# A change to a kernel

A Trainium2 kernel in Tile for eight cores. Each change is traced through the code before it is run; then its result is given, and at the end why.

## The inputs

From the reference program:

~~~python
kernel_name = 'mk_seq_postln_d2_jaxref_r8_2f73bf'
~~~

The reference program's inputs, by name, type and shape, before any split over the cores:

~~~text
L0_attn_x: bfloat16 [4, 1024, 128]
L0_attn_w_qkv: bfloat16 [128, 384]
L0_attn_b_qkv: bfloat16 [384]
L0_attn_w_proj: bfloat16 [128, 128]
L0_attn_b_proj: bfloat16 [128]
L0_ffn_Wr: bfloat16 [128, 8]
L0_ffn_br: bfloat16 [8]
L0_ffn_W1: bfloat16 [8, 128, 512]
L0_ffn_b1: bfloat16 [8, 512]
L0_ffn_W2: bfloat16 [8, 512, 128]
L0_ffn_b2: bfloat16 [8, 128]
L1_attn_Wq: bfloat16 [128, 128]
L1_attn_bq: bfloat16 [128]
L1_attn_Wk: bfloat16 [128, 128]
L1_attn_bk: bfloat16 [128]
L1_attn_Wv: bfloat16 [128, 128]
L1_attn_bv: bfloat16 [128]
L1_attn_Wo: bfloat16 [128, 128]
L1_attn_bo: bfloat16 [128]
L1_ffn_router_w: bfloat16 [32, 128]
L1_ffn_router_bias: bfloat16 [32]
L1_ffn_gate_w: bfloat16 [32, 128, 128]
L1_ffn_up_w: bfloat16 [32, 128, 128]
L1_ffn_down_w: bfloat16 [32, 128, 128]
L1_ffn_sgate_w: bfloat16 [512, 128]
L1_ffn_sup_w: bfloat16 [512, 128]
L1_ffn_sdown_w: bfloat16 [128, 512]
~~~

## The kernel

This version passes the check below. Parts that the changes do not touch are left out, as marked.

~~~python
import math
from itertools import chain
import ml_dtypes
import numpy as np
from concourse import bass, mybir
from concourse.kernels.custom_comms.mesh import (
    tile_mesh_allgather_device,
    tile_mesh_alltoall_device,
)
A = mybir.ActivationFunctionType
Op = mybir.AluOpType
BF = mybir.dt.bfloat16
F32 = mybir.dt.float32
X = mybir.AxisListType.X
GROUPS = [list(range(8))]
NT = 512
CAP = 615
BFN = ml_dtypes.bfloat16
BIG = float(np.float32(3.0e38).astype(BFN))
LIMIT = 70.0
def input_shard_spec():
    eight = ("core_a", "core_b", "hbm")
    return {
        "L0_attn_x": (("core_a", "core_b"), None, None),
        "L1_ffn_gate_w": (eight, None, None),
        "L1_ffn_up_w": (eight, None, None),
        "L1_ffn_down_w": (eight, None, None),
    }
def _split3(v):
    parts = []
    r = np.float64(v)
    for _ in range(3):
        p = np.float64(np.float32(r).astype(BFN))
        parts.append(p)
        r = r - p
    return parts
def _consts():
    p = np.arange(128)
# ... lines 39 to 68 left out
    pk[2] = n % 64
    pq = pk.copy()
    for i in range(7):
        pk[3 + i] = (n % 128) // 16 == i + 1
# ... lines 73 to 81 left out
    small[0, 128:] = np.tile(np.repeat([1.0, 0.0], 128), 2)
# ... lines 83 to 100 left out
    def pack(d, dt):
        offs, o, arrs = {}, 0, []
        for k, v in d.items():
            offs[k] = (o, v.shape[1])
            o += v.shape[1]
            arrs.append(v)
        return np.concatenate(arrs, 1).astype(dt), offs
    return pack(cb, BFN), pack(cf, np.float32), rows, cm, small, top
def kernel(tc, ins, outs):
    nc = tc.nc
# ... lines 111 to 118 left out
    PS = bass.MemoryType.PSUM
    with tc.tile_pool(name="w", bufs=1) as wp, tc.tile_pool(name="s", bufs=1) as sp:
        x_all = wp.tile([128, 2, 4, 128], BF, name="x_all")
        xin = ins["L0_attn_x"][:, :, :].rearrange("o (h i c r t) d -> (o c) i r h (t d)", h=2, i=4, c=2, r=32, t=2)
        cb = wp.tile([128, cb_np.shape[1]], BF, name="cb")
        nc.scalar.dma_start(out=cb[:], in_=cb_d[:, :])
        for c in range(2):
            for i in range(4):
                eng = nc.sync if i % 2 == 0 else nc.scalar
                eng.dma_start(
                    out=x_all[32 * i : 32 * i + 32, c].rearrange("p (h t) d -> p h (t d)", t=2), in_=xin[c, i]
                )
        wqkv = wp.tile([128, 384], BF, name="wqkv")
        nc.sync.dma_start(out=wqkv[:], in_=ins["L0_attn_w_qkv"][:, :])
        bb = wp.tile([2, 640], BF, name="bb")
        bqd = ins["L0_attn_b_qkv"][:].rearrange("(o n) -> o n", o=1)
        nc.gpsimd.dma_start(
            out=bb[0:1, 128:640].rearrange("p (v n) -> p v n", v=2),
            in_=bqd[:, 128:384].unsqueeze(1).to_broadcast([1, 2, 256]),
        )
        nc.gpsimd.dma_start(out=bb[1:2, :], in_=small_d[0:1, :])
        nc.gpsimd.dma_start(out=bb[0:1, 0:128], in_=bqd[:, 0:128])
        e8 = wp.tile([3, 128], BF, name="e8")
        nc.gpsimd.dma_start(out=e8[:], in_=small_d[1:4, 0:128])
        nc.scalar.preload_act_table_set("natural_log_exp_and_others")
        pid_v = nc.vector.partition_id()
        par_v = pid_v % 2
        bat_v = pid_v // 2
        wpr = wp.tile([128, 128], BF, name="wpr")
        nc.sync.dma_start(out=wpr[:], in_=ins["L0_attn_w_proj"][:, :])
        rowb = wp.tile([1, 1024], BF, name="rowb")
        def row(name, off, n):
            nc.gpsimd.dma_start(out=rowb[:, off : off + n], in_=ins[name][:].rearrange("(o n) -> o n", o=1))
            return rowb[0:1, off : off + n]
        bpr = row("L0_attn_b_proj", 0, 128)
        br = row("L0_ffn_br", 128, 8)
        wr = wp.tile([128, 8], BF, name="wr")
        nc.gpsimd.dma_start(out=wr[:], in_=ins["L0_ffn_Wr"][:, :])
        cf = wp.tile([128, cf_np.shape[1]], F32, name="cf")
        nc.sync.dma_start(out=cf[:], in_=cf_d[:, :])
        w12 = wp.tile([128, 2, 8, 512], BF, name="w12", tag="w12")
        w1 = w12[:, 0]
        w2 = w12[:, 1].rearrange("p e (c d) -> p e c d", c=4)
        b1 = wp.tile([128, 8, 4], BF, name="b1")
        nc.gpsimd.dma_start(out=b1[:], in_=ins["L0_ffn_b1"][:, :].rearrange("e (p c) -> p e c", c=4))
        b2 = wp.tile([128, 8, 128], BF, name="b2")
        nc.gpsimd.dma_start(
            out=b2[:], in_=ins["L0_ffn_b2"][:, :].rearrange("(o e) d -> o e d", o=1).to_broadcast([128, 8, 128])
        )
# ... lines 168 to 172 left out
        wat = wp.tile([128, 4, 128], BF, name="wat")
# ... lines 174 to 180 left out
        bqk = wp.tile([128, 2], BF, name="bqk")
        for i, nm in enumerate(("bq", "bk")):
            nc.gpsimd.dma_start(out=bqk[:, i : i + 1], in_=ins["L1_attn_" + nm][:].rearrange("(p o) -> p o", o=1))
        rows = wp.tile([128, rows_np.shape[1]], BF, name="rows")
        nc.gpsimd.memset(rows[:], 0.0)
        nc.gpsimd.dma_start(out=rows[0:10, :], in_=rows_d[:, :])
        cm = wp.tile([128, 128], BF, name="cm")
        nc.gpsimd.dma_start(out=cm[:], in_=cm_d[:, :])
        top = wp.tile([48, 512], BF, name="top")
        nc.gpsimd.dma_start(out=top[:], in_=top_d[:, :])
        rw1 = wp.tile([32, 128], BF, name="rw1")
        nc.gpsimd.dma_start(out=rw1[:], in_=ins["L1_ffn_router_w"][:, :])
        raw = wp.tile([128, 24, 128], BF, name="raw")
        for k, nm in enumerate(("gate", "up", "down")):
# ... lines 195 to 202 left out
        wt1 = wp.tile([128, 3, 4, 128], BF, name="wt1")
        wt = wp.tile([128, 8, 3, 4, 128], BF, name="wt")
        ws = wp.tile([128, 3, 4, 128], BF, name="ws")
        zz = wp.tile([128, 512], BF, name="zz")
        nc.vector.memset(zz[:], 0.0)
        ones = wp.tile([3, 512], BF, name="ones")
        nc.vector.memset(ones[:], 1.0)
        neg1 = wp.tile([128, 1], F32, name="neg1")
        nc.vector.memset(neg1[:], -1.0)
        epst = wp.tile([128, 1], F32, name="epst")
        nc.vector.memset(epst[:], 1e-5)
        onec = wp.tile([128, 1], BF, name="onec")
        nc.vector.memset(onec[:], 1.0)
        def cbs(k, rows=128):
            o, n = cbo[k]
            return cb[0:rows, o : o + n]
        def cfs(k, rows=128):
            o, n = cfo[k]
            return cf[0:rows, o : o + n]
        ident = cbs("ident")
        ones1 = ones[0:1, 0:128]
        def ln_nb(stt):
            mv, rs, nb = stt
            nc.vector.scalar_tensor_tensor(nb[:], mv[:, :, 0], -1.0, rs[:], Op.mult, Op.mult)
        def ln_stats(xs, tag, later=False):
            T = 2 * len(xs)
            st = sp.tile([128, T, 6], F32, name="st" + tag)
            mv = sp.tile([128, T, 2], F32, name="mv" + tag)
            rs = sp.tile([128, T], F32, name="rs" + tag)
            nb = sp.tile([128, T], F32, name="nb" + tag)
            for t in range(T):
                nc.vector.bn_stats(st[:, t, :], xs[t // 2][:, t % 2, :])
            for t in range(T):
                nc.vector.bn_aggr(mv[:, t, :], st[:, t, :])
            nc.scalar.activation(rs[:], mv[:, :, 1], A.Ln, bias=epst[:])
            nc.scalar.activation(rs[:], rs[:], A.Exp, scale=-0.5)
            if not later:
                ln_nb((mv, rs, nb))
            return mv, rs, nb
        def norm_v(dst, src, stt, t):
            mv, rs, nb = stt
            nc.vector.tensor_scalar(dst, src, mv[:, t, 0:1], rs[:, t : t + 1], Op.subtract, Op.mult)
        def norm_a(dst, src, stt, t):
            mv, rs, nb = stt
            nc.scalar.activation(dst, src, A.Identity, bias=nb[:, t : t + 1], scale=rs[:, t : t + 1])
        def layernorm(xs, tag):
            T = 2 * len(xs)
            stt = ln_stats(xs, tag)
            xf = sp.tile([128, T, 128], F32, name="xf" + tag)
            xh = sp.tile([128, T, 128], BF, name="xh" + tag)
            xl = sp.tile([128, T, 128], BF, name="xl" + tag)
            H = T // 2
            for i in range(H):
                for t in (2 * i, 2 * i + 1):
                    norm_a(xh[:, t, :], xs[i][:, t % 2, :], stt, t)
                h = H - 1 - i
                for t in (2 * h, 2 * h + 1):
                    norm_v(xf[:, t, :], xs[h][:, t % 2, :], stt, t)
            for h in reversed(range(T // 2)):
                ts = slice(2 * h, 2 * h + 2)
                nc.vector.tensor_tensor(xl[:, ts, :], xf[:, ts, :], xh[:, ts, :], Op.subtract)
            return xh, xl
        def flat(x):
            return x.rearrange("p t n -> p (t n)")
        s0 = tc.alloc_tile_pool(name="l0", bufs=1)
        pp_ = tc.alloc_tile_pool(name="psP", bufs=1, space=PS)
        pa = tc.alloc_tile_pool(name="psA", bufs=2, space=PS)
        pc = tc.alloc_tile_pool(name="psC", bufs=2, space=PS)
        nbt = [0]
        def bt(shape, dt, name):
            nbt[0] += 1
            return pp_.tile(shape, dt, name=name, tag=f"pv{nbt[0] % 2}")
# ... lines 275 to 278 left out
        def spin(pool, tag, n):
            pz = pool.tile([128, 512], F32, name="pz", tag=tag)
            for _ in range(n):
                nc.tensor.matmul(pz[:], lhsT=zz[:, 0:128], rhs=zz[:], start=True, stop=True)
        spin(pc, "pe", 8)
        xT = s0.tile([128, 2, 512], BF, name="xT")
        for c in range(2):
            pt = pa.tile([128, 512], BF, name="pt", tag="a")
            for t in range(4):
                nc.tensor.transpose(pt[:, 128 * t : 128 * t + 128], x_all[:, c, t, :], ident)
            if c == 0:
                nc.vector.tensor_copy(xT[:, c, :], pt[:])
            else:
                nc.scalar.copy(xT[:, c, :], pt[:])
        xoT = sp.tile([128, 512], BF, name="xoT")
        nc.vector.tensor_copy(xoT[:], xT[:, bass.ds(par_v, 1), :].rearrange("p o n -> p (o n)"))
        kf = s0.tile([128, 8, 128], BF, name="kf")
        va = s0.tile([128, 8, 128], BF, name="va")
        ek = s0.tile([128, 8, 128], BF, name="ek")
        for u in range(4):
            if u < 2:
                pk = bt([128, 2, 256], F32, "pk")
            else:
                pk = pc.tile([128, 2, 256], F32, name="pk", tag="ph")
# ... lines 303 to 314 left out
            if u % 2 == 0:
                nc.vector.tensor_copy(va[:, us, :], pk[:, :, 128:256])
            else:
                nc.scalar.copy(va[:, us, :], pk[:, :, 128:256])
        qf = s0.tile([128, 512], BF, name="qf")
        eq = s0.tile([128, 512], BF, name="eq")
        pq = pa.tile([128, 512], F32, name="pq", tag="a")
# ... lines 322 to 325 left out
        pkv = pa.tile([128, 132], F32, name="pkv", tag="a")
        for k in range(8):
            nc.tensor.matmul(pkv[:, 0:128], lhsT=va[:, k, :], rhs=kf[:, k, :], start=(k == 0), stop=(k == 7))
        for k in range(8):
            nc.tensor.matmul(pkv[:, 128:129], lhsT=kf[:, k, :], rhs=onec[:], start=(k == 0), stop=(k == 7))
        ksb = s0.tile([128, 128], BF, name="ksb")
        kvb = s0.tile([128, 128], BF, name="kvb")
        ksc = sp.tile([128, 1], F32, name="ksc")
        nc.vector.tensor_copy(ksc[:], pkv[:, 128:129])
        nc.vector.tensor_scalar(ksb[:], cbs("bd"), ksc[:], None, Op.mult)
        nc.vector.tensor_tensor(kvb[:], pkv[:, 0:128], cbs("bd"), Op.mult)
        py1 = [pc.tile([128, 2, 128], F32, name="py1", tag="pe") for _ in range(2)]
        for h in range(2):
            nc.tensor.matmul(
                flat(py1[h][:]), lhsT=ones1, rhs=bpr.unsqueeze(1).to_broadcast([1, 2, 128]), start=True, stop=False,
                skip_group_check=True,
            )
            for v in range(2):
                t = 2 * h + v
                nc.tensor.matmul(
                    py1[h][:, v, :], lhsT=xoT[:, 128 * t : 128 * t + 128], rhs=ident, start=False, stop=False,
                    skip_group_check=True,
                )
        pden = bt([128, 512], F32, "pden")
        nc.tensor.matmul(pden[:], lhsT=e8[:], rhs=ones[:], start=True, stop=False)
        nc.tensor.matmul(pden[:], lhsT=ksb[:], rhs=qf[:], start=False, stop=True)
        pkw = pa.tile([128, 128], F32, name="pkw", tag="a")
        nc.tensor.matmul(pkw[:], lhsT=kvb[:], rhs=wpr[:], start=True, stop=True)
        kvw = s0.tile([128, 128], BF, name="kvw")
        qn = s0.tile([128, 512], BF, name="qn")
        rden = s0.tile([128, 512], F32, name="rden")
        nc.vector.tensor_copy(kvw[:], pkw[:])
        for i in range(2):
            cs = slice(256 * i, 256 * i + 256)
            nc.scalar.activation(rden[:, cs], pden[:, cs], A.Ln)
            nc.scalar.activation(rden[:, cs], rden[:, cs], A.Exp, scale=-1.0)
            nc.vector.tensor_tensor(qn[:, cs], qf[:, cs], rden[:, cs], Op.mult)
            for t in (2 * i, 2 * i + 1):
                nc.tensor.matmul(
                    py1[i][:, t % 2, :], lhsT=qn[:, 128 * t : 128 * t + 128], rhs=kvw[:], start=False, stop=True,
                    skip_group_check=True,
                )
        wparts = [
            (wt1[:].rearrange("p a e n -> p (a e n)")[:, 0:1024], 0, 8),
            (wt1[:].rearrange("p a e n -> p (a e n)")[:, 1024:1536], 8, 4),
            (ws[:].rearrange("p a e n -> p (a e n)")[:, 0:1024], 12, 8),
            (ws[:].rearrange("p a e n -> p (a e n)")[:, 1024:1536], 20, 4),
        ]
        def wtrans(q):
            dst, base, n = wparts[q]
            pw = pc.tile([128, 1024], BF, name="pw", tag="ph" if q >= 2 else "pe")
            for i in range(n):
                nc.tensor.transpose(pw[:, 128 * i : 128 * i + 128], raw[:, base + i, :], ident)
            return lambda: (nc.vector.tensor_copy if q < 2 else nc.scalar.copy)(dst, pw[:, 0 : 128 * n])
        spin(pc, "ph", 8)
        x1h, x1l = layernorm(py1, "1")
        nc.scalar.preload_act_table_set("silu_and_others")
        def top_gates(pl, E, K, tag, T=4):
            bc = [128, T, E]
            m8 = sp.tile([128, T, 8], F32, name="m8" + tag)
            for t in range(T):
                nc.vector.max(m8[:, t, :], pl[:, t, :])
            ex = sp.tile(bc, F32, name="ex" + tag)
            mk = sp.tile(bc, F32, name="mk" + tag)
            nc.vector.tensor_tensor(ex[:], pl[:], m8[:, :, 0:1].to_broadcast(bc), Op.subtract)
            nc.scalar.activation(ex[:], ex[:], A.Tanh, scale=0.5)
            nc.vector.tensor_tensor(mk[:], pl[:], m8[:, :, K - 1 : K].to_broadcast(bc), Op.is_ge)
            den = sp.tile(bc, F32, name="den" + tag)
            nc.vector.tensor_scalar(den[:], ex[:], -1.0, 1.0, Op.mult, Op.add)
            nc.vector.reciprocal(den[:], den[:])
            nc.vector.scalar_tensor_tensor(ex[:], ex[:], 1.0, den[:], Op.add, Op.mult)
            sm = sp.tile([128, T], F32, name="sm" + tag)
            nc.vector.reduce_sum(sm[:], ex[:], axis=X)
            nc.vector.tensor_tensor(ex[:], ex[:], mk[:], Op.mult)
            nc.vector.reciprocal(sm[:], sm[:])
            nc.vector.tensor_tensor(ex[:], ex[:], sm[:].unsqueeze(2).to_broadcast(bc), Op.mult)
            return ex
        def logits(pl, xhT, xlT, w, bias, T=4):
            E = pl.shape[2]
            nc.tensor.matmul(
                flat(pl[:]), lhsT=ones1, rhs=bias.unsqueeze(1).to_broadcast([1, T, E]), start=True, stop=False,
                skip_group_check=True,
            )
            for xx in (xhT, xlT):
                for t in range(T):
                    nc.tensor.matmul(
                        pl[:, t, :], lhsT=xx[:, 128 * t : 128 * t + 128], rhs=w, start=False, stop=True,
                        skip_group_check=True,
                    )
        wqp = sp.tile([128, 4, 128], BF, name="wqp")
        wkp = sp.tile([128, 4, 128], BF, name="wkp")
        aq = sp.tile([128, 4, 128], BF, name="aq")
        ak = sp.tile([128, 4, 128], BF, name="ak")
        pqr = sp.tile([128, 512], BF, name="pqr")
        for wpad, wsrc, aug, asrc, bsrc in ((wqp, wat[:, 0, :], aq, 0, bq1), (wkp, wat[:, 1, :], ak, 512, bk1)):
            nc.gpsimd.memset(wpad[:], 0.0)
            nc.gpsimd.tensor_copy(
                wpad[:].rearrange("p g (j i) -> p (g j) i", i=32)[:, :, 0:8], wsrc.rearrange("p (g i) -> p g i", i=8)
            )
            nc.gpsimd.tensor_copy(aug[:].rearrange("p g n -> p (g n)"), rows[:, asrc : asrc + 512])
            nc.gpsimd.tensor_copy(
                aug[0:1].rearrange("p g (j i) -> p (g j) i", i=32)[:, :, 0:8], bsrc.rearrange("p (g i) -> p g i", i=8)
            )
# ... lines 429 to 433 left out
        msk = sp.tile([128, 64], BF, name="msk")
# ... lines 435 to 437 left out
        oe = sp.tile([128, 8, 4, 128], BF, name="oe", tag="oe")
        thr_all = sp.tile([128, 8], F32, name="thr_all")
        w1v = w1.rearrange("p e (h c) -> p e c h", c=4)
        hp = tc.alloc_tile_pool(name="hid", bufs=2)
        gT = s0.tile([8, 512], F32, name="gT")
        gv = s0.tile([8, 512], F32, name="gv")
        x1T = sp.tile([128, 512], BF, name="x1T")
        x1lT = sp.tile([128, 512], BF, name="x1lT")
        for xx, xxT in ((x1h, x1T), (x1l, x1lT)):
            pt = pa.tile([128, 512], BF, name="ptx", tag="a")
# ... lines 448 to 455 left out
        PASSES = 6
        lo = sp.tile([128, PASSES + 1], F32, name="lo")
        def search():
            pg = pa.tile([8, 512], F32, name="pg", tag="a")
# ... lines 460 to 466 left out
            vb = s0.tile([128, 512], F32, name="vb")
            nc.vector.tensor_copy(vb[:], pvb[:])
            thr = sp.tile([128, PASSES + 1], F32, name="thr")
            tb = sp.tile([128, PASSES + 1], F32, name="tb")
            cnt = sp.tile([128, PASSES], F32, name="cnt")
            nn = sp.tile([128, PASSES], F32, name="nn")
            junk = s0.tile([128, 512], F32, name="junk")
            junk2 = s0.tile([128, 16], F32, name="junk2")
# ... lines 475 to 477 left out
            for k in range(PASSES):
                wk = 16.0 ** -(k + 1)
                nc.vector.tensor_scalar(
                    junk[:], vb[:], thr[:, k : k + 1], None, Op.is_ge, Op.add, accum_out=cnt[:, k : k + 1]
                )
                yield
                pcn = pa.tile([128, 16], F32, name="pcn", tag="a")
                nc.tensor.matmul(
                    pcn[:], lhsT=cnt[:, k : k + 1].to_broadcast([128, 128]), rhs=cfs("hot"), start=True, stop=True
                )
                if k + 1 < PASSES:
                    nc.vector.tensor_tensor(tb[:, k : k + 1], lo[:, k : k + 1], cf[:, ro + k + 1 : ro + k + 2], Op.add)
                nc.vector.tensor_scalar(
                    junk2[:, 0:15], pcn[:, 1:16], CAP - 0.5, None, Op.is_ge, Op.add, accum_out=nn[:, k : k + 1]
                )
                if k + 1 < PASSES:
                    nc.vector.scalar_tensor_tensor(
                        thr[:, k + 1 : k + 2], nn[:, k : k + 1], wk, tb[:, k : k + 1], Op.mult, Op.add
                    )
                nc.vector.scalar_tensor_tensor(
                    lo[:, k + 1 : k + 2], nn[:, k : k + 1], wk, lo[:, k : k + 1], Op.mult, Op.add
                )
            tile_mesh_allgather_device(
                tc, thr_all[:].unsqueeze(2), lo[:, PASSES : PASSES + 1], "R p c -> S p R c", replica_groups=GROUPS
            )
        hes = {}
        def w2_part(e, t):
            pe, he = hes[e]
            for c in range(4):
                nc.tensor.matmul(
                    pe[:, t, :], lhsT=he[:, c, 128 * t : 128 * t + 128], rhs=w2[:, e, c, :],
                    start=(c == 0), stop=(c == 3),
                )
            if t == 3:
                nc.vector.tensor_tensor(
                    oe[:, e], pe[:], b2[:, e, :].unsqueeze(1).to_broadcast([128, 4, 128]), Op.add
                )
        srch = search()
        py = []
        kp = sp.tile([128, 4, 8], F32, name="kp")
        dgs = {}
        def keep():
            nc.vector.tensor_tensor(kp[:], gm[:], thr_all[:].unsqueeze(1).to_broadcast([128, 4, 8]), Op.is_ge)
            nc.vector.tensor_tensor(kp[:], kp[:], gm[:], Op.mult)
            for e in range(8):
                dgs[e] = hp.tile([128, 4, 128], BF, name=f"dg{e}", bufs=1)
            for e in range(8):
                nc.gpsimd.tensor_scalar(dgs[e][:, 3, :], ident, kp[:, 3, e : e + 1], None, Op.mult)
        def diag(e):
            for t in range(3 if e < 4 else 2):
                nc.vector.tensor_scalar(dgs[e][:, t, :], ident, kp[:, t, e : e + 1], None, Op.mult)
        def diag_a():
            for t, e in [(2, e) for e in range(4, 8)]:
                nc.scalar.activation(dgs[e][:, t, :], ident, A.Copy, scale=kp[:, t, e : e + 1])
        def py_start():
            for h in range(2):
                py.append(bt([128, 2, 128], F32, "py"))
                for i, xx in enumerate((x1h, x1l)):
                    nc.tensor.matmul(
                        flat(py[h][:]), lhsT=ident, rhs=flat(xx[:, 2 * h : 2 * h + 2, :]), start=(i == 0), stop=False,
                        skip_group_check=True,
                    )
        def combine(e):
            for t in range(4):
                nc.tensor.matmul(
                    py[t // 2][:, t % 2, :], lhsT=dgs[e][:, t, :], rhs=oe[:, e, t, :], start=False, stop=(e == 7),
                    skip_group_check=True,
                )
        at = (7, 19, 24, 29, 34, 39, 44, 49)
        for step in range(32):
            e, c = step // 4, step % 4
            if 2 * step in at:
                next(srch, None)
            if e < 8:
                if c == 0:
                    hes[e] = (pc.tile([128, 4, 128], F32, name="pe", tag="pe"), hp.tile([128, 4, 512], BF, name="he"))
                ph = pc.tile([128, 512], F32, name="ph", tag="ph")
                nc.tensor.matmul(ph[:], lhsT=w1v[:, e, c, :], rhs=x1T[:], start=True, stop=True)
                nc.scalar.activation(hes[e][1][:, c, :], ph[:], A.Silu, bias=b1[:, e, c : c + 1])
            if 2 * step + 1 in at:
                next(srch, None)
            if 0 < e < 8:
                w2_part(e - 1, c)
            if step == 28:
                keep()
            if step == 31:
                py_start()
                diag_a()
            if step >= 28:
                diag(step - 28)
        diag(4)
        diag(5)
        for t in range(3):
            w2_part(7, t)
        w2_part(7, 3)
        for d in range(8):
            if d >= 6:
                diag(d)
            combine(d)
        wev = [wtrans(q) for q in range(4)]
        spin(pa, "a", 4)
        nc.scalar.preload_act_table_set("natural_log_exp_and_others")
        stt2 = ln_stats(py, "2", later=True)
        wev[0]()
        ln_nb(stt2)
        xf2 = sp.tile([128, 4, 128], F32, name="xf2")
        x2h = sp.tile([128, 4, 128], BF, name="xh2")
        x2l = sp.tile([128, 4, 128], BF, name="xl2")
        for t in (2, 3):
            norm_v(x2h[:, t, :], py[1][:, t % 2, :], stt2, t)
        for t in (0, 1):
            norm_a(x2h[:, t, :], py[0][:, t % 2, :], stt2, t)
        x2T = sp.tile([128, 512], BF, name="x2T")
        x2v = x2T[:].rearrange("d (h p t) -> d h t p", h=2, t=2)
        for h, cp in ((1, nc.vector.tensor_copy), (0, nc.scalar.copy)):
            pt = pa.tile([128, 2, 128], BF, name="ptx2", tag="a")
            for t in range(2):
                nc.tensor.transpose(pt[:, t, :], x2h[:, 2 * h + t, :], ident)
            cp(x2v[:, h], pt[:])
        for fn in wev[1:4]:
            fn()
        for t in range(4):
            norm_v(xf2[:, t, :], py[t // 2][:, t % 2, :], stt2, t)
        xg = sp.tile([128, 8, 512], BF, name="xg", tag="xg")
        tile_mesh_allgather_device(tc, xg[:], x2T[:], "R p f -> S p R f", replica_groups=GROUPS)
        hp.release()
        pc.release()
        pa.release()
        s0.release()
        pq_ = tc.alloc_tile_pool(name="psQ", bufs=6, space=PS, reuse_waits="tile")
        prp = tc.alloc_tile_pool(name="pr", bufs=4)
        fp = tc.alloc_tile_pool(name="f1", bufs=3)
        QT = sp.tile([128, 4, 512], BF, name="QT")
        QD = sp.tile([128, 4, 512], BF, name="QD")
        KT = sp.tile([128, 4, 1024], BF, name="KT")
        VA = sp.tile([128, 8, 16, 9], BF, name="VA")
        def q_bank():
            return pq_.tile([128, 512], F32, name="pj", tag="pj")
        mx2 = sp.tile([16, 2], F32, name="mx2")
        mxg = sp.tile([16, 8, 2], F32, name="mxg")
        sq = prp.tile([128, 3, 512], BF, name="P")
        for i in range(2):
            pn = q_bank()
            nc.tensor.matmul(pn[:], lhsT=wat[:, i, :], rhs=x2T[:], start=True, stop=True)
            nc.scalar.activation(sq[:, i, :], pn[:], A.Square, bias=bqk[:, i : i + 1])
        def q_proj(g):
            pj = q_bank()
            nc.tensor.matmul(pj[:], lhsT=aq[:, g, :], rhs=pqr[:], start=True, stop=False)
            nc.tensor.matmul(pj[:], lhsT=wqp[:, g, :], rhs=x2T[:], start=False, stop=True)
            nc.scalar.copy(QD[:, g, :], pj[:])
            return lambda: nc.vector.tensor_scalar(QT[:, g, :], QD[:, g, :], cfs("rowm"), None, Op.mult)
        later = []
        for i in range(2):
            later.append(q_proj(i))
            ph2 = bt([16, 512], F32, "ph2")
            nc.tensor.matmul(ph2[:], lhsT=cbs("hd"), rhs=sq[:, i, :], start=True, stop=True)
            nc.vector.reduce_max(mx2[:, i : i + 1], ph2[:], axis=X)
        tile_mesh_allgather_device(tc, mxg[:], mx2[:], "R p c -> S p R c", replica_groups=GROUPS)
        tile_mesh_allgather_device(
            tc, wt[:].rearrange("p r a e n -> p r (a e n)"), wt1[:].rearrange("p a e n -> p (a e n)"),
            "R p f -> S p R f", replica_groups=GROUPS,
        )
        nc.gpsimd.memset(VA[:], 1.0)
        for h in range(2):
            ts = slice(2 * h, 2 * h + 2)
            nc.vector.tensor_tensor(x2l[:, ts, :], xf2[:, ts, :], x2h[:, ts, :], Op.subtract)
        for i in range(2, 4):
            later.append(q_proj(i))
        for fn in later[0:2]:
            fn()
        rwT = sp.tile([128, 32], BF, name="rwT")
        prw = bt([128, 32], BF, "prw")
        nc.tensor.transpose(prw[:], rw1[:], cb[0:32, 0:32])
        nc.vector.tensor_copy(rwT[:], prw[:])
        kts = [(g, 0) for g in range(4)] + [("v", 0)] + [(g, 1) for g in range(4)] + [("v", 1)]
        def k_pre(k, pj):
            g, c = kts[k]
            if g == "v":
                lh, rh = ones1, bv1.unsqueeze(1).to_broadcast([1, 4, 128])
            else:
                lh, rh = ak[:, g, :], pkt[:, 512 * c : 512 * c + 512]
            nc.tensor.matmul(pj[:], lhsT=lh, rhs=rh, start=True, stop=False, skip_group_check=True)
        def k_main(k, pj):
            g, c = kts[k]
            if g == "v":
                for v in range(4):
                    kb = 4 * c + v
                    nc.tensor.matmul(
                        pj[:, 128 * v : 128 * v + 128], lhsT=xk[:, 128 * kb : 128 * kb + 128], rhs=wat[:, 2, :],
                        start=False, stop=True, skip_group_check=True,
                    )
                (nc.scalar.copy if c else nc.vector.tensor_copy)(
                    VA[:, 4 * c : 4 * c + 4, :, 0:8], pj[:].rearrange("p (k h e) -> p k h e", h=16, e=8)
                )
                return
            cs = slice(512 * c, 512 * c + 512)
            nc.tensor.matmul(pj[:], lhsT=wkp[:, g, :], rhs=xk[:, cs], start=False, stop=True, skip_group_check=True)
            if k in (0, 2, 5, 7):
                nc.scalar.copy(KT[:, g, cs], pj[:])
            else:
                nc.vector.tensor_copy(KT[:, g, cs], pj[:])
        pjs = [q_bank() for _ in range(6)]
        for k in range(6):
            k_pre(k, pjs[k])
        xk = sp.tile([128, 1024], BF, name="xk")
        xgv = xg[:].rearrange("p (b c) f -> p b c f", c=2)
        for c in range(2):
            nc.vector.tensor_copy(
                xk[:].rearrange("p (i c r) -> p c i r", c=2, r=64)[:, c],
                xgv[:, bass.ds(bat_v, 1), c, :].rearrange("p o (i r) -> p (o i) r", r=64),
            )
        for fn in later[2:4]:
            fn()
        for k in range(6):
            k_main(k, pjs[k])
            if k == 4:
                mxa = sp.tile([16, 2], F32, name="mxa")
                safe = sp.tile([16, 1], BF, name="safe")
                nc.vector.reduce_max(mxa[:], mxg[:].rearrange("p r c -> p c r"), axis=X)
                nc.vector.tensor_tensor(mxa[:, 0:1], mxa[:, 0:1], mxa[:, 1:2], Op.mult)
                nc.vector.tensor_scalar(safe[:], mxa[:, 0:1], 8.0 * LIMIT * LIMIT, None, Op.is_lt)
        flag = sp.tile([1, 1], mybir.dt.int32, name="flag")
        pjs = [bt([128, 512], F32, "pj2") for _ in range(2)] + [q_bank() for _ in range(2)]
        for k in range(6, 10):
            pj = pjs[k - 6]
            k_pre(k, pj)
            k_main(k, pj)
            if k == 7:
                pfl = pq_.tile([1, 1], F32, name="pfl", tag="pj")
                nc.tensor.matmul(pfl[:], lhsT=safe[:], rhs=onec[0:16, :], start=True, stop=True)
                nc.vector.tensor_scalar(flag[:], pfl[:], -1.0, 16.0, Op.mult, Op.add)
        unsafe = nc.values_load(
            flag[0:1, 0:1], engines=(mybir.EngineType.PE, mybir.EngineType.DVE), min_val=0, max_val=16
        )
        pq_.release()
        px = tc.alloc_tile_pool(name="psX", bufs=2, space=PS, reuse_waits="tile")
        def s_tile():
            return px.tile([128, 3, 512], F32, name="S", tag="S")
        def shift_by_max():
            f2 = prp.tile([128, 3, 256], F32, name="fb2", tag="P")
            f3 = prp.tile([128, 3, 512], BF, name="fb3", tag="P")
            m2 = f3[:, 0, 0:128]
            mq = f3[:, 0, 128:384]
            nc.vector.tensor_copy(
                m2.rearrange("p (a n) -> p a n", a=2), msk[:].unsqueeze(1).to_broadcast([128, 2, 64])
            )
            pm = bt([128, 128], BF, "pm")
            nc.tensor.transpose(pm[:], m2, ident)
            half = BIG / 2
            nc.vector.memset(mq[64:128, 0:128], 0.0)
            nc.vector.memset(mq[0:64, 128:256], -half)
            for i in range(2):
                r = slice(64 * i, 64 * i + 64)
                nc.vector.tensor_scalar(mq[r, 128 * i : 128 * i + 128], pm[r, :], 0.5, half, Op.mult, Op.subtract)
            mx = f2[:, 0, 0:64].rearrange("p (t h) -> p t h", t=4)
            heads = [(g, j) for j in range(4) for g in range(4)]
            for t in range(4):
                nk = 256 * (t + 1)
                per = 1536 // nk
                for h0 in range(0, 16, per):
                    hs = heads[h0 : h0 + per]
                    S = s_tile()
                    sv = S[:].rearrange("p b n -> p (b n)")
                    for i, (g, j) in enumerate(hs):
                        r = slice(32 * j, 32 * j + 32)
                        a = nk * i
                        while a < nk * i + nk:
                            b = min(nk * i + nk, (a // 512 + 1) * 512)
                            nc.tensor.matmul(
                                sv[:, a:b], lhsT=QT[r, g, 128 * t : 128 * t + 128],
                                rhs=KT[r, g, a - nk * i : b - nk * i], start=True, stop=False,
# ... lines 749 to 780 left out
        for hf in range(2):
            b0 = 4 * hf
            q0 = 256 * hf
            dst = gd if hf else fb
            for g in range(4):
                for j in range(4):
                    dst.append([
                        (g, j, b0, 0, q0, 256), (g, j, b0 + 3, 256, q0 + 192, 64), (g, j, b0 + 1, 320, q0 + 64, 192),
                    ])
            for j in range(4):
                dst.insert(0 if hf else 8, [(g, j, b0 + 2, 128 * g, q0 + 128, 128) for g in range(4)])
        for kb in range(0, 4, 2):
            for g in range(4):
# ... lines 794 to 796 left out
        def take(lst, used):
            cand = [b for b in lst if b[0][1] not in used] or lst
            left = [sum(c[0][1] == j for c in lst) for j in range(4)]
            b = max(cand, key=lambda b: left[b[0][1]])
            lst.remove(b)
            used.add(b[0][1])
            banks.append(b)
        for k in range(24):
            used = set()
            if k < 8:
                pick = (fb, fb, go) if k % 2 else (fb, fb, fb)
            else:
                pick = (gd, gd, go) if k in (8, 9, 15, 17) else (gd, go, go)
            for lst in pick:
                take(lst, used)
        assert not (fb or go or gd)
        last0 = 7
        NCH = len(banks) // 3
        pv = [pp_.tile([128, 2, 16, 9], F32, name=f"pv{i}", tag=f"pv{i}") for i in range(2)]
        started = [False, False]
        Ps = {}
        def diag_offs(segs):
            offs = [s[3] for s in segs if s[4] == 64 * s[2]]
            if offs == [0, 128, 256, 384]:
                return [(0, 4, 128)]
            if offs == [0, 256, 320]:
                return [(0, 1, 64), (256, 2, 64)]
            assert offs == []
            return []
        def qk(k):
            S = s_tile()
            P = prp.tile([128, 3, 512], BF, name="P")
            bk = banks[3 * k : 3 * k + 3]
            n = max(len(s) for s in bk)
            for i in range(n):
                for b, segs in enumerate(bk):
# ... lines 833 to 838 left out
                    if q0 == 64 * kb:
                        parts = [(QD, 0, 64)] + ([(QT, 64, N - 64)] if N > 64 else [])
                    for qsrc, o, w in parts:
                        nc.tensor.matmul(
# ... lines 843 to 847 left out
        def mask(k):
            P = Ps[k]
# ... lines 850 to 862 left out
        def pvm(k):
            P = Ps.pop(k)
# ... lines 865 to 878 left out
        wgd = [nc.dram_tensor(f"wg_scratch{i}", [32, 256], BF) for i in range(2)]
        wbc = [wp.tile([128, 32, 256], BF, name=f"wbc{i}", tag=("w12", "big")[i]) for i in range(2)]
        res = {}
        def rsqrt(stt):
            mv, rs, nb = stt
            v = sp.tile([128, 2], F32, name="nwv")
            a = sp.tile([128, 2], F32, name="nwa")
            i0 = sp.tile([128, 2], mybir.dt.int32, name="nwi")
# ... lines 887 to 898 left out
        def bn(src, stt, st):
            mv = stt[0]
            for t in range(2):
                nc.vector.bn_stats(st[:, t, :], src[:, t, :])
            for t in range(2):
                nc.vector.bn_aggr(mv[:, t, :], st[:, t, :])
        def post(hf):
# ... lines 906 to 909 left out
            F = {}
            def tl(name, shape, dt=F32):
                F[name] = sp.tile(shape, dt, name=name + s)
                return F[name]
            rc1 = tl("rc1", [128, 2, 16])
            o1 = tl("o1", [128, 2, 128], BF)
# ... lines 916 to 929 left out
            def pt_(shape, dt, name):
                return pp_.tile(shape, dt, name=name + s, tag=tag)
            def o_norm():
                nc.vector.reciprocal(rc1[:], pv[hf][:, :, :, 8])
                nc.vector.tensor_tensor(
                    o1[:].rearrange("p t (h e) -> p t h e", e=8), pv[hf][:, :, :, 0:8],
                    rc1[:].unsqueeze(3).to_broadcast([128, 2, 16, 8]), Op.mult,
                )
            def o_tr():
                pt = pt_([128, 256], BF, "pto")
                for t in range(2):
                    nc.tensor.transpose(pt[:, 128 * t : 128 * t + 128], o1[:, t, :], ident)
                F["pto"] = pt
            def o_ev():
                nc.vector.tensor_copy(o1T[:].rearrange("p a b -> p (a b)"), F["pto"][:])
            def pre():
                if hf == 0:
                    F["pp"] = pt_([128, 2, 128], F32, "pp")[:]
                else:
                    F["pp"] = yp[0][:, 2:4, :]
                pp = F["pp"]
# ... lines 951 to 959 left out
            def proj():
                pp = F["pp"]
                for t in range(2):
                    nc.tensor.matmul(
                        pp[:, t, :], lhsT=o1T[:, :, t], rhs=wat[:, 3, :], start=False, stop=True, skip_group_check=True
                    )
            def bn_():
                bn(F["pp"], stt, st)
            def rstd():
                nc.scalar.activation(stt[1][:], stt[0][:, :, 1], A.Ln, bias=epst[:])
                nc.scalar.activation(stt[1][:], stt[1][:], A.Exp, scale=-0.5)
            F["nw"] = rsqrt(stt)
            def nw():
                next(F["nw"], None)
            def nb():
                ln_nb(stt)
            def xf_(t):
                norm_v(xf[:, t, :], F["pp"][:, t, :], stt, t)
            def xh_():
                for t in range(2):
                    norm_a(xh[:, t, :], F["pp"][:, t, :], stt, t)
            def xhv():
                nc.vector.tensor_copy(xh[:], xf[:])
            def xl_():
                nc.vector.tensor_tensor(xl[:], xf[:], xh[:], Op.subtract)
            def x_tr():
                pt = F["ptx"] = pt_([128, 2, 256], BF, "ptx")
                for i, xx in enumerate((xh, xl)):
                    for t in range(2):
                        nc.tensor.transpose(pt[:, i, 128 * t : 128 * t + 128], xx[:, t, :], ident)
            def x_ev():
                nc.vector.tensor_copy(x3T[:], F["ptx"][:])
                res[hf] = (xh, xl, x3T)
            def lg():
                F["pl"] = pt_([128, 2, 32], F32, "pl3")
                logits(F["pl"], x3T[:, 0, :], x3T[:, 1, :], rwT[:], rb1, T=2)
            def mx():
                pl = F["pl"]
                for t in range(2):
                    nc.vector.max(m8[:, t, :], pl[:, t, :])
                nc.vector.tensor_tensor(ex[:], pl[:], m8[:, :, 0:1].to_broadcast(bc), Op.subtract)
                nc.vector.tensor_tensor(mk[:], pl[:], m8[:, :, 3:4].to_broadcast(bc), Op.is_ge)
            def expo():
                if hf == 0:
                    nc.scalar.activation(ex[:], ex[:], A.Exp)
                else:
                    nc.scalar.activation(ex[:], ex[:], A.Tanh, scale=0.5)
            def gate0():
                if hf == 1:
                    den = tl("den", bc)
                    nc.vector.tensor_scalar(den[:], ex[:], -1.0, 1.0, Op.mult, Op.add)
                    nc.vector.reciprocal(den[:], den[:])
                    nc.vector.scalar_tensor_tensor(ex[:], ex[:], 1.0, den[:], Op.add, Op.mult)
            def gate1():
                nc.vector.reduce_sum(sm[:], ex[:], axis=X)
                nc.vector.tensor_tensor(ex[:], ex[:], mk[:], Op.mult)
                nc.vector.reduce_sum(s4[:], ex[:], axis=X)
            def gate2():
                nc.vector.scalar_tensor_tensor(s4[:], sm[:], 1e-12, s4[:], Op.mult, Op.max)
                nc.vector.reciprocal(s4[:], s4[:])
                nc.vector.tensor_tensor(wg[:], ex[:], s4[:].unsqueeze(2).to_broadcast(bc), Op.mult)
            def g_tr():
                pg3 = pt_([32, 256], BF, "pg3")
                for t in range(2):
                    nc.tensor.transpose(pg3[:, 128 * t : 128 * t + 128], wg[:, t, :], ident)
                F["pg3"] = pg3
            def g_ev():
                nc.vector.tensor_copy(wgT[:], F["pg3"][:])
                nc.sync.dma_start(out=wgd[hf][:, :], in_=wgT[:])
                for q in range(4):
                    nc.sync.dma_start(
                        out=wbc[hf][:, 8 * q : 8 * q + 8, :],
                        in_=wgd[hf][8 * q : 8 * q + 8, :].rearrange("(o e) n -> o e n", o=1).to_broadcast([128, 8, 256]),
                    )
            return dict(
                o_norm=o_norm, o_tr=o_tr, proj=proj, rstd=rstd, nb=nb, xf0=lambda: xf_(0), xf1=lambda: xf_(1), xh=xh_,
                xl=xl_, x_tr=x_tr, x_ev=x_ev, lg=lg, mx=mx, ex=expo, g0=gate0, g1=gate1, g2=gate2, g_tr=g_tr,
                o_ev=o_ev, pre=pre, pre1=lambda: next(F.setdefault("pg", pre()), None), bn=bn_, nw=nw, xhv=xhv, g_ev=g_ev,
            )
        def finish(hf):
            s = str(hf)
            y4 = sp.tile([128, 2, 128], BF, name="y4" + s)
            if hf == 0:
                st = sp.tile([128, 2, 6], F32, name="st40")
                stt = tuple(sp.tile(sh, F32, name=nm) for sh, nm in (([128, 2, 2], "mv40"), ([128, 2], "rs40"), ([128, 2], "nb40")))
# ... lines 1045 to 1048 left out
                for t in range(2):
                    norm_v(y4[:, t, :], py4[hf][:, t, :], stt, t)
            else:
                stt = ln_stats([py4[hf]], "4" + s)
                norm_v(y4[:, 0, :], py4[hf][:, 0, :], stt, 0)
                norm_a(y4[:, 1, :], py4[hf][:, 1, :], stt, 1)
            yg = sp.tile([128, 8, 2, 128], BF, name="yg" + s, tag=("oe", "xg")[hf])
# ... lines 1056 to 1060 left out
            for k in range(8):
                i, c = k // 2, k % 2
                eng = nc.sync if hf == 0 or k % 2 == 0 else nc.scalar
                eng.dma_start(out=od[hf, i, c], in_=ygv[32 * i : 32 * i + 32, c])
        gu = {}
        xws = {}
        def gating(hf, n_, force=None):
            if n_ < 2 or (hf, n_) in xws:
                return
            xT_ = res[hf][2][:, 0, :]
            i0 = 2 * (n_ - 2)
            xw = fp.tile([128, 2, 256], BF, name="xw", bufs=16)
            eng = force or nc.vector
            eng.tensor_tensor(
                xw[:], wbc[hf][:, i0 : i0 + 2, :], xT_.unsqueeze(1).to_broadcast([128, 2, 256]), Op.mult
            )
            xws[hf, n_] = xw
        def gate_up(hf, n_, spins=0):
            xT_ = res[hf][2][:, 0, :]
            if n_ < 2:
                wsl, xw = [ws[:, :, 2 * n_ + i] for i in range(2)], None
            else:
                i0 = 2 * (n_ - 2)
                wsl = [wt[:, (i0 + i) // 4, :, (i0 + i) % 4] for i in range(2)]
                gating(hf, n_)
                xw = xws.pop((hf, n_))
            pgt = pg_.tile([128, 512], F32, name="pgt")
            put = pg_.tile([128, 512], F32, name="put")
# ... lines 1089 to 1092 left out
            for i in range(2):
                nc.tensor.matmul(
                    put[:, 256 * i : 256 * i + 256], lhsT=wsl[i][:, 1],
                    rhs=xT_ if n_ < 2 else xw[:, i, :], start=True, stop=True,
                )
            gu[hf, n_] = (pgt, put, wsl)
        def act_pair(hf, n_):
            pgt, put, wsl = gu[hf, n_]
            sg = fp.tile([128, 512], BF, name="sg")
            nc.scalar.activation(sg[:], pgt[:], A.Silu)
            hh = fp.tile([128, 2, 256], BF, name="hh", bufs=4)
            if (n_ % 2 if hf == 0 else n_ % 3 == 2):
                us = fp.tile([128, 512], BF, name="us")
                nc.scalar.copy(us[:], put[:])
                nc.vector.tensor_tensor(flat(hh[:]), us[:], sg[:], Op.mult)
            else:
                nc.vector.tensor_tensor(flat(hh[:]), put[:], sg[:], Op.mult)
            gu[hf, n_] = (hh, wsl)
        def down(hf, n_):
            hh, wsl = gu.pop((hf, n_))
            for i in range(2):
                for t in range(2):
                    nc.tensor.matmul(
                        py4[hf][:, t, :], lhsT=hh[:, i, 128 * t : 128 * t + 128], rhs=wsl[i][:, 2],
                        start=False, stop=True, skip_group_check=True,
                    )
        py4 = {}
        yp = {}
        def resid(hf):
            x3h, x3l, x3T = res[hf]
            yp[hf] = pp_.tile([128, 4, 128], F32, name=f"py4{hf}", tag=f"pv{hf}")
            py4[hf] = yp[hf][:, 0:2, :]
            for i, xx in enumerate((x3h, x3l)):
                nc.tensor.matmul(
                    flat(py4[hf]), lhsT=ident, rhs=flat(xx[:]), start=(i == 0), stop=False, skip_group_check=True
                )
                yield
# ... lines 1130 to 1134 left out
        def run(steps, names):
            for nm in names.split():
                steps[nm]()
        qk(0)
        qk(1)
        for k in range(NCH):
# ... lines 1141 to 1143 left out
            if k == NCH - 2:
                px.release()
                pg_ = tc.alloc_tile_pool(name="psG", bufs=3, space=PS, reuse_waits="tile")
# ... lines 1147 to 1155 left out
            if k == NCH - 3:
                for n_ in range(2, 18):
                    gating(0, n_, nc.gpsimd)
        seq = [(hf, n_) for hf in range(2) for n_ in range(18)]
        nc.scalar.preload_act_table_set("silu_and_others")
# ... lines 1161 to 1168 left out
        def more():
            for n_ in range(2, 18):
                if n_ % 4:
                    gating(1, n_, nc.gpsimd)
        steps1["more"] = more
        steps1["rest"] = lambda: list(early)
        def step(i):
            run(steps1, plan1.get((k, i), ""))
# ... lines 1177 to 1204 left out
~~~

## The check

Each version is built for the chip and then run in the instruction-level simulator with its race detector on. The run must end, and the outputs must be finite and agree with the reference within bounds. A version can fail by a data race, a semaphore race, a deadlock, NaN or inf, wrong values, a read of memory that it has not written, or a refusal by the build. The simulator fills memory that was never written with NaN and refuses most reads of bytes that still belong to an earlier tile. Tile gives a tile its slot at its first write; tiles of one tag take their slots in the order in which the code first writes them, while other ready work may be reordered; a deadlock over slots is found when the kernel is built. The race detector takes semaphore waits and drains, with what follows from them, as order. Queue order serves between TensorE's matmuls and transposes, except in the row-tile case below; on another engine it does not order a compute instruction's write after an earlier compute instruction's read, whatever the distance. It also counts as data races, when nothing orders them, two engines on one PSUM bank and 32-partition quadrant, reads included; two matmuls from different row tiles of one tiling mode into one bank and quadrant; and two Pool instructions in which different Q7 cores both read or both write the same 16 partitions, the cores being counted from each operand's start partition. A wait on an engine's compute instruction covers its earlier compute instructions. Most reads of SBUF or PSUM bytes last written under another tensor's name are refused, padding included.

## Change 1, to the kernel above

~~~diff
--- before.py
+++ after.py
@@ -368,7 +368,8 @@
         wparts = [
             (wt1[:].rearrange("p a e n -> p (a e n)")[:, 0:1024], 0, 8),
             (wt1[:].rearrange("p a e n -> p (a e n)")[:, 1024:1536], 8, 4),
-            (ws[:].rearrange("p a e n -> p (a e n)")[:, 0:1024], 12, 8),
+            (ws[:].rearrange("p a e n -> p (a e n)")[:, 0:512], 12, 4),
+            (ws[:].rearrange("p a e n -> p (a e n)")[:, 512:1024], 16, 4),
             (ws[:].rearrange("p a e n -> p (a e n)")[:, 1024:1536], 20, 4),
         ]
         def wtrans(q):
@@ -376,7 +377,7 @@
             pw = pc.tile([128, 1024], BF, name="pw", tag="ph" if q >= 2 else "pe")
             for i in range(n):
                 nc.tensor.transpose(pw[:, 128 * i : 128 * i + 128], raw[:, base + i, :], ident)
-            return lambda: (nc.vector.tensor_copy if q < 2 else nc.scalar.copy)(dst, pw[:, 0 : 128 * n])
+            return lambda: (nc.vector.tensor_copy if q in (0, 1, 3) else nc.scalar.copy)(dst, pw[:, 0 : 128 * n])
         spin(pc, "ph", 8)
         x1h, x1l = layernorm(py1, "1")
         nc.scalar.preload_act_table_set("silu_and_others")
@@ -521,13 +522,13 @@
             nc.vector.tensor_tensor(kp[:], kp[:], gm[:], Op.mult)
             for e in range(8):
                 dgs[e] = hp.tile([128, 4, 128], BF, name=f"dg{e}", bufs=1)
-            for e in range(8):
+            for e in range(6):
                 nc.gpsimd.tensor_scalar(dgs[e][:, 3, :], ident, kp[:, 3, e : e + 1], None, Op.mult)
         def diag(e):
-            for t in range(3 if e < 4 else 2):
+            for t in range(3 if e < 4 else 2 if e < 6 else 1):
                 nc.vector.tensor_scalar(dgs[e][:, t, :], ident, kp[:, t, e : e + 1], None, Op.mult)
         def diag_a():
-            for t, e in [(2, e) for e in range(4, 8)]:
+            for t, e in [(2, e) for e in range(4, 8)] + [(t, e) for e in (6, 7) for t in (1, 3)]:
                 nc.scalar.activation(dgs[e][:, t, :], ident, A.Copy, scale=kp[:, t, e : e + 1])
         def py_start():
             for h in range(2):
@@ -570,15 +571,18 @@
         for t in range(3):
             w2_part(7, t)
         w2_part(7, 3)
+        wev = {2: wtrans(2)}
         for d in range(8):
             if d >= 6:
                 diag(d)
             combine(d)
-        wev = [wtrans(q) for q in range(4)]
+        wev.update({q: wtrans(q) for q in (0, 1, 3)})
         spin(pa, "a", 4)
         nc.scalar.preload_act_table_set("natural_log_exp_and_others")
+        wev[2]()
         stt2 = ln_stats(py, "2", later=True)
         wev[0]()
+        wev[4] = wtrans(4)
         ln_nb(stt2)
         xf2 = sp.tile([128, 4, 128], F32, name="xf2")
         x2h = sp.tile([128, 4, 128], BF, name="xh2")
@@ -594,8 +598,8 @@
             for t in range(2):
                 nc.tensor.transpose(pt[:, t, :], x2h[:, 2 * h + t, :], ident)
             cp(x2v[:, h], pt[:])
-        for fn in wev[1:4]:
-            fn()
+        for q in (1, 4, 3):
+            wev[q]()
         for t in range(4):
             norm_v(xf2[:, t, :], py[t // 2][:, t % 2, :], stt2, t)
         xg = sp.tile([128, 8, 512], BF, name="xg", tag="xg")
@@ -666,13 +670,13 @@
                         pj[:, 128 * v : 128 * v + 128], lhsT=xk[:, 128 * kb : 128 * kb + 128], rhs=wat[:, 2, :],
                         start=False, stop=True, skip_group_check=True,
                     )
-                (nc.scalar.copy if c else nc.vector.tensor_copy)(
+                nc.vector.tensor_copy(
                     VA[:, 4 * c : 4 * c + 4, :, 0:8], pj[:].rearrange("p (k h e) -> p k h e", h=16, e=8)
                 )
                 return
             cs = slice(512 * c, 512 * c + 512)
             nc.tensor.matmul(pj[:], lhsT=wkp[:, g, :], rhs=xk[:, cs], start=False, stop=True, skip_group_check=True)
-            if k in (0, 2, 5, 7):
+            if k in (0, 2, 5, 7, 8):
                 nc.scalar.copy(KT[:, g, cs], pj[:])
             else:
                 nc.vector.tensor_copy(KT[:, g, cs], pj[:])
@@ -690,7 +694,7 @@
             fn()
         for k in range(6):
             k_main(k, pjs[k])
-            if k == 4:
+            if k == 3:
                 mxa = sp.tile([16, 2], F32, name="mxa")
                 safe = sp.tile([16, 1], BF, name="safe")
                 nc.vector.reduce_max(mxa[:], mxg[:].rearrange("p r c -> p c r"), axis=X)
@@ -702,7 +706,7 @@
             pj = pjs[k - 6]
             k_pre(k, pj)
             k_main(k, pj)
-            if k == 7:
+            if k == 8:
                 pfl = pq_.tile([1, 1], F32, name="pfl", tag="pj")
                 nc.tensor.matmul(pfl[:], lhsT=safe[:], rhs=onec[0:16, :], start=True, stop=True)
                 nc.vector.tensor_scalar(flag[:], pfl[:], -1.0, 16.0, Op.mult, Op.add)
~~~

### Trace

1. Hunks in the diff's order.
 - `wparts`: the third entry (`ws` columns 0:1024, base 12, n 8) becomes two entries, 0:512 (base 12, n 4) and 512:1024 (base 16, n 4); the old index 3 becomes index 4.
 - `wtrans`: evacuation is on VectorE for q in (0, 1, 3) and on ScalarE for 2 and 4.
 - `keep`, `diag`, `diag_a`: for e = 6, 7 the slices t = 1 and t = 3 of `dgs[e]` move to ScalarE.
 - After the FFN loop: `wtrans(2)` goes ahead of the combines; `wev` becomes a dict; `wev[2]()` goes ahead of `ln_stats`; `wtrans(4)` follows `wev[0]()`. PSUM tags `pe` and `ph`, two slots each.
 - Evacuation loop: `for q in (1, 4, 3)`.
 - `k_main`: the `VA` copy is always on VectorE; the `KT` copy for k = 8 goes to ScalarE.
 - `mxa`/`safe` at k == 3 instead of 4.
 - `pfl`/`flag` at k == 8 instead of 7; tag `pj`, six slots.

2. Coverage of `ws` and `raw`. `raw` is [128, 24, 128]. The entries read 0..7, 8..11, 12..15, 16..19 and 20..23, so all 24 blocks once. `ws` is 3*4*128 = 1536 columns; 0:512, 512:1024 and 1024:1536 cover it. Destination widths are 128*n: 1024, 512, 512, 512, 512, matching `pw[:, 0 : 128 * n]`. For n = 4 only 512 of the 1024 columns of `pw` are written, and exactly those are read, so no unwritten PSUM is read. Blocks 12..23 still land in `ws` in the same order.

3. Is every closure called? `wev` gets key 2, then 0, 1, 3 through `update`, then 4. Calls are `wev[2]()`, `wev[0]()`, then 1, 4, 3: five calls for five parts. `wev[4]` is assigned before the loop. The lambda takes `q`, `dst`, `pw`, `n` from its own `wtrans` call, so the outer `for q` cannot change them. Every part of `wt1` and `ws` is therefore evacuated.

4. Slots of tag `ph`. Could five transposed parts over two slots per tag deadlock? Up to step 31 the `ph` tiles are FFN tiles, each read by its own Silu `nc.scalar.activation(hes[e][1][:, c, :], ph[:], A.Silu, ...)`. Part 2 is first written after the `w2_part(7, ...)` calls and needs the release of the step-30 tile, which depends on its Silu alone. Part 3 takes the other slot after the step-31 Silu. Part 4 is the third `ph` tile and needs part 2 released; its only reader is `wev[2]()`, placed in the code before `wev[4] = wtrans(4)`. That ScalarE copy needs only part 2's four transposes and depends on nothing issued later. No cycle.

5. Slots of tag `pe`. Parts 0 and 1 follow the `pe` tiles of experts 6 and 7. Their readers are the `oe` adds at `t == 3` of `w2_part(6, 3)` and `w2_part(7, 3)`, both earlier in the code. `wtrans(0)` and `wtrans(1)` stay in that order. This closes as well.

6. Can the early transposes damage the open `py` accumulation? `py_start` opens groups in the banks of tags `pv0`/`pv1`, and `combine` accumulates with `start=False`. The Trainium skill, on PSUM, says a 1- or 2-byte transpose clears its own bank's bits as `first_mm` does and overwrites there. `wtrans(2)` writes a `ph` tile of 1024*2 = 2048 bytes, one whole bank, different from the `pv` banks, which stay live. The `py` bits survive. The transpose output has unit step, 128-column runs and offsets of 256 bytes, so each pair fills an aligned word.

7. Two engines on one bank: part 2 is read by ScalarE while TensorE writes parts 0, 1, 3 and the spin tile in tag `a`. Those are other tiles, each a full bank. Part 4 reuses part 2's bank only after the release that waits for the ScalarE read. VectorE's part 3 and ScalarE's part 4 are in different `ph` slots. No bank meeting.

8. The diagonals, by t. For e = 0..3: `diag` writes 0, 1, 2 and Pool writes 3. For e = 4, 5: `diag` writes 0, 1, `diag_a` writes 2, Pool writes 3. For e = 6, 7: `range(1)` gives t = 0 on VectorE, `(2, e)` gives 2, and `[(t, e) for e in (6, 7) for t in (1, 3)]` gives 1 and 3. All 32 slices are written once. `diag_a()` runs at step 31, after `keep()` at step 28 created the tiles and `kp`; `diag(6)` and `diag(7)` are called just before their `combine`. No slice is read unwritten.

9. Legality of the four new activations: `ident` is bf16 SBUF, output bf16 SBUF, `scale=kp[:, t, e : e + 1]` is a [128, 1] fp32 SBUF operand. The Trainium skill allows ScalarE a per-partition pointer scale and lists copy among the fillers of every table set, so the active set does not matter. The product of 0/1 with a gate, rounded to bf16, has the same value as the Pool or VectorE form. Each `dg{e}` is its own tag with `bufs=1`, so a ScalarE first write for 6 and 7 alters only who takes the slot.

10. `wev[2]()` after `preload_act_table_set("natural_log_exp_and_others")`: a ScalarE copy under a set that has it. It touches nothing of `mv2` or `rs2`. Closed.

11. `k_main`. `kts` indices: 0..3 are (g, 0), 4 is ("v", 0), 5..8 are (g, 1), 9 is ("v", 1). k = 8 is g = 3, c = 1, so its `KT` copy is fp32 PSUM to bf16 SBUF on ScalarE, as for k = 7. k = 9 writes `VA[:, 4:8, :, 0:8]` on VectorE from fp32 PSUM, an ordinary cast copy; the earlier Pool memset of `VA` is a tracked write before it and column 8 keeps its 1.0.

12. `mxa`/`safe` at k == 3: the reads are of `mxg`, whose allgather was called before the K loop. `safe` is read first by the `pfl` matmul at k == 8. The earlier place on VectorE can stall the k = 4 copy on the gather, but the gather needs nothing of the K loop, and `mx2` is already computed. No loop back.

13. `pfl` at k == 8 in tag `pj`. The six tiles of k = 0..5 occupy the six slots; k = 6, 7 use `bt`. First writes now run k = 8, `pfl`, k = 9, formerly `pfl`, k = 8, k = 9. A tile takes its slot at its first write, so the order of `tile()` calls is no obstacle. Those three need three releases, given by the copies of k = 0, 1, 2, all issued earlier. `flag` is written before `nc.values_load`, which follows the loop; `pq_.release()` comes after that. Nothing waits on a later instruction.

14. Weighing. No slot cycle, no uncovered slice, no illegal operand and no shared bank was found. The riskiest new access is the first write of part 4 over part 2's `ph` bank; it is closed by `wev[2]()` standing ahead of `wev[4] = wtrans(4)`. Next is the `first_mm`-like clear by `wtrans(2)` amid open groups, closed by separate banks. Left-out lines (such as those of `gate_up`) read `ws` and `VA`, whose contents are unchanged. The forecast is a pass.

Verdict before the run: it passes the check (chance of passing: 94 in 100).

### Result

The version passed the check.

## Why change 1 passed

A near version was refused by the build:

~~~text
ValueError: I-878 (InstTensorCopy): ins[0], tensor 'pw_838', is in PSUM, which the Pool engine (nc.gpsimd) cannot read or write, and the compiler refuses it. Issue this instruction on nc.vector or nc.scalar, or give it a tensor in SBUF
~~~

From that version to this one:

~~~diff
--- before.py
+++ after.py
@@ -369,5 +369,6 @@
             (wt1[:].rearrange("p a e n -> p (a e n)")[:, 0:1024], 0, 8),
             (wt1[:].rearrange("p a e n -> p (a e n)")[:, 1024:1536], 8, 4),
-            (ws[:].rearrange("p a e n -> p (a e n)")[:, 0:1024], 12, 8),
+            (ws[:].rearrange("p a e n -> p (a e n)")[:, 0:512], 12, 4),
+            (ws[:].rearrange("p a e n -> p (a e n)")[:, 512:1024], 16, 4),
             (ws[:].rearrange("p a e n -> p (a e n)")[:, 1024:1536], 20, 4),
         ]
@@ -377,5 +378,5 @@
             for i in range(n):
                 nc.tensor.transpose(pw[:, 128 * i : 128 * i + 128], raw[:, base + i, :], ident)
-            return lambda: (nc.vector.tensor_copy, nc.vector.tensor_copy, nc.gpsimd.tensor_copy, nc.scalar.copy)[q](dst, pw[:, 0 : 128 * n])
+            return lambda: (nc.vector.tensor_copy if q in (0, 1, 3) else nc.scalar.copy)(dst, pw[:, 0 : 128 * n])
         spin(pc, "ph", 8)
         x1h, x1l = layernorm(py1, "1")
@@ -571,14 +572,16 @@
             w2_part(7, t)
         w2_part(7, 3)
+        wev = {2: wtrans(2)}
         for d in range(8):
             if d >= 6:
                 diag(d)
             combine(d)
-        wev = {q: wtrans(q) for q in (0, 2, 1, 3)}
+        wev.update({q: wtrans(q) for q in (0, 1, 3)})
         spin(pa, "a", 4)
         nc.scalar.preload_act_table_set("natural_log_exp_and_others")
+        wev[2]()
         stt2 = ln_stats(py, "2", later=True)
         wev[0]()
-        wev[2]()
+        wev[4] = wtrans(4)
         ln_nb(stt2)
         xf2 = sp.tile([128, 4, 128], F32, name="xf2")
@@ -596,6 +599,6 @@
                 nc.tensor.transpose(pt[:, t, :], x2h[:, 2 * h + t, :], ident)
             cp(x2v[:, h], pt[:])
-        wev[1]()
-        wev[3]()
+        for q in (1, 4, 3):
+            wev[q]()
         for t in range(4):
             norm_v(xf2[:, t, :], py[t // 2][:, t % 2, :], stt2, t)
~~~

The easiest place to break was the evacuation of the transposed weights. Each `pw` tile comes from `pc`, a PSUM pool, so its reader must be an engine that reaches PSUM. The line that keeps this right is `return lambda: (nc.vector.tensor_copy if q in (0, 1, 3) else nc.scalar.copy)(dst, pw[:, 0 : 128 * n])`, which picks only VectorE or ScalarE.

The near version chose from a tuple whose entry for q = 2 was `nc.gpsimd.tensor_copy`. Its build stopped at I-878, an InstTensorCopy whose ins[0] `pw_838` is in PSUM. That q = 2 is the call meant is plain from the only Pool entry in the tuple. The rule stands in the message and in the Trainium skill's PSUM page: GpSimd cannot access PSUM.

The next risk was five parts over two slots per tag. Tag `ph` takes parts 2, 3 and 4. Part 4 needs the slot of part 2, and `wev[2]()` stands before `wev[4] = wtrans(4)`; that copy waits only on the four transposes of part 2. The split also covers `ws`: 512 + 512 + 512 = 1536 columns, from `raw` blocks 12 to 23. All five closures are called, and the diagonals for experts 6 and 7 are each written once per t.

On a chip. No chip run of this version is shown, and a pass in the simulator leaves that open.

The trace in hindsight. The forecast was right. Steps 2 to 5 and 8 decided it: coverage, closures called, slots released in order, each diagonal slice written once. Step 7 placed the readers of `pw` on VectorE and ScalarE but never named Pool's bar from PSUM, the rule the near version broke. In step 13, `pfl` formerly followed `k_main` of k = 7, whose tile comes from `bt`, so its order of `pj` first writes is right; the six tiles of k = 0 to 5 hold the six slots by then, and the copies of k = 0, 1 and 2 give the three releases. The pass settles the slot doubts in steps 4, 5 and 13. Step 14 rested on left-out readers being unaffected.

To carry over. When a change moves the evacuation of a PSUM tile between engines, check that every engine the selector can pick may read PSUM, and that a split into more tiles leaves no reused slot's reader waiting on the next first write or on work queued behind it.
